# Rescheduling the attention steps among the up, cast and down steps of the static plan

A Trainium2 kernel in raw Bass, reviewed for correctness before it was run.

## The reference

~~~python
import numpy as np
import jax
import jax.numpy as jnp
def _softmax(x, axis=-1):
    return jax.nn.softmax(x, axis=axis)
def _gelu(x):
    return jax.nn.gelu(x, approximate=True)
def _silu(x):
    return jax.nn.silu(x)
def _sigmoid(x):
    return jax.nn.sigmoid(x)
def _layernorm(x, axis=-1, eps=1e-05):
    m = jnp.mean(x, axis=axis, keepdims=True)
    v = jnp.var(x, axis=axis, keepdims=True)
    return (x - m) / jnp.sqrt(v + eps)
def _scatter_add(tgt, idx, src, axis=0):
    return tgt.at[idx].add(src)
def _segment_sum(src, seg, n):
    return jax.ops.segment_sum(src, seg, n)
kernel_name = 'mk_prb_d1_jaxref_r8_4991f8'
def setup_inputs(seed: int=0):
    np.random.seed(seed)
    _w = jnp.asarray
    def _L0_attn_setup():
        import jax, jax.numpy as jnp
        import numpy as np
        D = 128
        N = 64
        EPS = 1e-06
        key = jax.random.key(seed)
        ks = jax.random.split(key, 10)
        sD = 1.0 / np.sqrt(D)
        sN = 1.0 / np.sqrt(N)
        x = jax.random.normal(ks[0], (8, 512, D), dtype=jnp.float32)
        A_log = jax.random.normal(ks[1], (N,), dtype=jnp.float32)
        WB = jax.random.uniform(ks[2], (N, D), jnp.float32, -sD, sD)
        bB = jax.random.uniform(ks[3], (N,), jnp.float32, -sD, sD)
        WC = jax.random.uniform(ks[4], (N, D), jnp.float32, -sD, sD)
        bC = jax.random.uniform(ks[5], (N,), jnp.float32, -sD, sD)
        Wd = jax.random.uniform(ks[6], (1, D), jnp.float32, -sD, sD)
        bd = jax.random.uniform(ks[7], (1,), jnp.float32, -sD, sD)
        Wo = jax.random.uniform(ks[8], (D, N), jnp.float32, -sN, sN)
        bo = jax.random.uniform(ks[9], (D,), jnp.float32, -sN, sN)
        return {'x': x, 'A_log': A_log, 'WB': WB, 'bB': bB, 'WC': WC, 'bC': bC, 'Wd': Wd, 'bd': bd, 'Wo': Wo, 'bo': bo}
    _L0_attn_in = _L0_attn_setup()
    def _L0_ffn_setup():
        import jax, jax.numpy as jnp
        import numpy as np
        from jax import lax
        DIM = 128
        INTER = 64
        N_EXPERTS = 16
        TOPK = 4
        ROUTE_SCALE = 2.5
        VOCAB = 4000
        def _silu_and_mul(gu):
            gate, up = jnp.split(gu, 2, axis=-1)
            return jax.nn.silu(gate) * up
        key = jax.random.key(seed)
        ks = jax.random.split(key, 8)
        x = jax.random.normal(ks[0], (2, 64, DIM), dtype=jnp.float32)
        input_ids = jax.random.randint(ks[1], (2, 64), 0, VOCAB)
        s = 0.02
        gate_w = jax.random.normal(ks[2], (N_EXPERTS, DIM), dtype=jnp.float32) * s
        gate_b = jax.random.normal(ks[3], (N_EXPERTS,), dtype=jnp.float32) * s
        w13 = jax.random.normal(ks[4], (N_EXPERTS, 2 * INTER, DIM), dtype=jnp.float32) * s
        w2 = jax.random.normal(ks[5], (N_EXPERTS, DIM, INTER), dtype=jnp.float32) * s
        w13_s = jax.random.normal(ks[6], (2 * INTER, DIM), dtype=jnp.float32) * s
        w2_s = jax.random.normal(ks[7], (DIM, INTER), dtype=jnp.float32) * s
        return {'x': x, 'input_ids': input_ids, 'gate_w': gate_w, 'gate_b': gate_b, 'w13': w13, 'w2': w2, 'w13_s': w13_s, 'w2_s': w2_s}
    _L0_ffn_in = _L0_ffn_setup()
    _d = {'L0_attn_x': _L0_attn_in['x'], 'L0_attn_A_log': _L0_attn_in['A_log'], 'L0_attn_WB': _L0_attn_in['WB'], 'L0_attn_bB': _L0_attn_in['bB'], 'L0_attn_WC': _L0_attn_in['WC'], 'L0_attn_bC': _L0_attn_in['bC'], 'L0_attn_Wd': _L0_attn_in['Wd'], 'L0_attn_bd': _L0_attn_in['bd'], 'L0_attn_Wo': _L0_attn_in['Wo'], 'L0_attn_bo': _L0_attn_in['bo'], 'L0_ffn_input_ids': _L0_ffn_in['input_ids'], 'L0_ffn_gate_w': _L0_ffn_in['gate_w'], 'L0_ffn_gate_b': _L0_ffn_in['gate_b'], 'L0_ffn_w13': _L0_ffn_in['w13'], 'L0_ffn_w2': _L0_ffn_in['w2'], 'L0_ffn_w13_s': _L0_ffn_in['w13_s'], 'L0_ffn_w2_s': _L0_ffn_in['w2_s']}
    _x0 = _d['L0_attn_x']
    _d['L0_attn_x'] = jax.random.normal(jax.random.fold_in(jax.random.key(seed), 1), (4, 512, 128), dtype=_x0.dtype)
    del _x0
    return _d
def reference(L0_attn_x, L0_attn_A_log, L0_attn_WB, L0_attn_bB, L0_attn_WC, L0_attn_bC, L0_attn_Wd, L0_attn_bd, L0_attn_Wo, L0_attn_bo, L0_ffn_input_ids, L0_ffn_gate_w, L0_ffn_gate_b, L0_ffn_w13, L0_ffn_w2, L0_ffn_w13_s, L0_ffn_w2_s):
    def _L0_attn_ref(x, A_log, WB, bB, WC, bC, Wd, bd, Wo, bo):
        import jax, jax.numpy as jnp
        import numpy as np
        D = 128
        N = 64
        EPS = 1e-06
        A = -jax.nn.softplus(A_log)
        B_t = jnp.einsum('bld,nd->bln', x, WB) + bB
        _C_proj = jnp.einsum('bld,nd->bln', x, WC) + bC
        Delta = jax.nn.softplus(jnp.einsum('bld,nd->bln', x, Wd) + bd)
        dA = jnp.exp(A * Delta)
        dB = (dA - 1.0) / (A + EPS) * B_t
        conv = jnp.cumprod(dA, axis=1)
        ones = jnp.ones_like(dA[:, :1, :])
        Ct = jnp.concatenate([ones, conv[:, :-1, :]], axis=1)
        z = dB / (Ct + EPS)
        s = jnp.cumsum(z, axis=1)
        X_state = Ct * s
        Y = jnp.einsum('bln,dn->bld', Ct * X_state, Wo) + bo
        return Y
    def _L0_ffn_ref(x, input_ids, gate_w, gate_b, w13, w2, w13_s, w2_s):
        import jax, jax.numpy as jnp
        import numpy as np
        from jax import lax
        DIM = 128
        INTER = 64
        N_EXPERTS = 16
        TOPK = 4
        ROUTE_SCALE = 2.5
        VOCAB = 4000
        def _silu_and_mul(gu):
            gate, up = jnp.split(gu, 2, axis=-1)
            return jax.nn.silu(gate) * up
        B, S, D = x.shape
        xt = x.reshape(-1, D)
        T = xt.shape[0]
        scores = jax.nn.sigmoid(xt.astype(jnp.float32) @ gate_w.T)
        biased = scores + gate_b
        _, idx = lax.top_k(biased, TOPK)
        w = jnp.take_along_axis(scores, idx, axis=-1)
        w = w / jnp.sum(w, axis=-1, keepdims=True)
        w = w * ROUTE_SCALE
        comb = jnp.zeros((T, N_EXPERTS), jnp.float32)
        comb = comb.at[jnp.arange(T)[:, None], idx].add(w)
        comb = comb.astype(x.dtype)
        def expert_body(y, args):
            w13_e, w2_e, c_e = args
            h = _silu_and_mul(xt @ w13_e.T)
            return (y + c_e[:, None] * (h @ w2_e.T), None)
        y, _ = lax.scan(expert_body, jnp.zeros_like(xt), (w13, w2, comb.T))
        y = y + _silu_and_mul(xt @ w13_s.T) @ w2_s.T
        return y.astype(x.dtype).reshape(B, S, D)
    x = L0_attn_x
    xn = _layernorm(x, axis=-1)
    x = x + _L0_attn_ref(xn, L0_attn_A_log, L0_attn_WB, L0_attn_bB, L0_attn_WC, L0_attn_bC, L0_attn_Wd, L0_attn_bd, L0_attn_Wo, L0_attn_bo) + _L0_ffn_ref(xn, L0_ffn_input_ids, L0_ffn_gate_w, L0_ffn_gate_b, L0_ffn_w13, L0_ffn_w2, L0_ffn_w13_s, L0_ffn_w2_s)
    return x
_drawn_inputs = setup_inputs
def setup_inputs(seed=0):
    import zlib
    import numpy as np
    out = dict(_drawn_inputs(seed))
    spreads = {}
    factors = {'L0_attn_A_log': 3.142,
     'L0_attn_bB': 8.0,
     'L0_attn_Wd': 5.953,
     'L0_ffn_gate_w': 8.0,
     'L0_ffn_gate_b': 8.0,
     'L0_ffn_w13': 8.0,
     'L0_ffn_w2': 8.0,
     'L0_ffn_w13_s': 8.0,
     'L0_ffn_w2_s': 8.0,
     'L0_attn_bo': 8.0}
    for name, (base, spread) in spreads.items():
        noise = np.random.default_rng([zlib.crc32(name.encode()), seed]).standard_normal(out[name].shape)
        drawn = base * np.exp(spread * noise) if base else spread * noise
        out[name] = jnp.asarray(drawn.astype(out[name].dtype))
    for name, factor in factors.items():
        out[name] = (out[name] * factor).astype(out[name].dtype)
    return out
~~~

## The kernel before

This version deadlocked:

~~~text
DeadlockException: Deadlock detected!
simulate(): machine quiescent with 14 timeline(s) still parked — deadlock:
  core 0 I-1250: parked on DeviceAcquire { device: Engine { engine: PE, component: WAIT_STAGE }, role: OTHER, parts: DeviceParts { mask: 65535, mode: 0 } }
  core 0 I-1250: parked on SemWait { wait: SyncWait { sync_type: semaphore, id: 145, ant_name: Some("h_done"), wait_mode: sem_ge_imm, wait_value: Some(9), wait_reg: None }, receive_overhead_ns: 29 }
  core 0 I-1252: parked on DeviceAcquire { device: Engine { engine: PE, component: WAIT_STAGE }, role: OTHER, parts: DeviceParts { mask: 65535, mode: 0 } }
  core 0 I-1253: parked on DeviceAcquire { device: Engine { engine: PE, component: WAIT_STAGE }, role: OTHER, parts: DeviceParts { mask: 65535, mode: 0 } }
  core 0 I-1254: parked on DeviceAcquire { device: Engine { engine: PE, component: WAIT_STAGE }, role: OTHER, parts: DeviceParts { mask: 65535, mode: 0 } }
  core 0 I-1257: parked on DeviceAcquire { device: Engine { engine: PE, component: WAIT_STAGE }, role: OTHER, parts: DeviceParts { mask: 65535, mode: 0 } }
  core 0 I-148: parked on SemWait { wait: SyncWait { sync_type: semaphore, id: 146, ant_name: Some("hh_done"), wait_mode: sem_ge_imm, wait_value: Some(9), wait_reg: None }, receive_overhead_ns: 8 }
  core 0 I-370: parked on SemWait { wait: SyncWait { sync_type: semaphore, id: 140, ant_name: Some("attn_done"), wait_mode: sem_ge_imm, wait_value: Some(1), wait_reg: None }, receive_overhead_ns: 4 }
[cut]
~~~

~~~python
from contextlib import ExitStack
import numpy as np
import concourse.bass as bass
from concourse import mybir
F32 = mybir.dt.float32
F32R = mybir.dt.float32r
BF16 = mybir.dt.bfloat16
ALU = mybir.AluOpType
ACT = mybir.ActivationFunctionType
AX_X = mybir.AxisListType.X
P = 128
BATCH, SEQ, D = 4, 512, 128
STATES = 64
EXPERTS, INTER, TOPK = 16, 64, 4
ROUTE_SCALE = 2.5
ATTN_EPS, LN_EPS = 1e-6, 1e-5
TILE = SEQ
TILES = BATCH
SUB = TILE // P
BLOCKS = TILES * SUB
PAIRS = EXPERTS // 2
STEPS = PAIRS + 1
GROUPS = BATCH // 2
ROUTE = EXPERTS + 2
PARTS = 3
ROW = EXPERTS + 1
KSEL = PARTS * ROW
TAKEN = -3.0e38
FILLER = -2.0e38
WIDE = EXPERTS + 8 - TOPK
C_ROUTE = 0
C_UP = C_ROUTE + ROUTE
C_SHARED = C_UP + PAIRS * 256
C_B = C_SHARED + 256
C_DOWN = C_B + 256
C_TAIL = C_DOWN + PAIRS * 128
C_END = C_TAIL + 256
LOADS = [(0, C_UP + 256), (C_UP + 256, C_UP + 4 * 256), (C_UP + 4 * 256, C_DOWN), (C_DOWN, C_END)]
PIECES = [(0, C_UP + 256)] + [(C_UP + 256 * e, C_UP + 256 * (e + 1)) for e in range(1, PAIRS)] + [
    (C_SHARED, C_DOWN), (C_DOWN, C_DOWN + 512), (C_DOWN + 512, C_TAIL), (C_TAIL, C_END)]
V_ALOG, V_BB, V_BO, V_BD, V_GB = 0, 1, 2, 3, 4
V_END = V_GB + EXPERTS
SELECTORS = PAIRS + 2
SILU_BUFS = 3
V_BUFS = 14
H_BUFS = 3
SPLIT_BUFS = 4
LEAD = 2
def piece_of(column):
    return next(n for n, (a, b) in enumerate(PIECES) if a <= column < b)
def load_of(piece):
    return next(n for n, (a, b) in enumerate(LOADS) if a <= PIECES[piece][0] < b)
def make_plan():
    plan = [("stats", 0), ("split", 0), ("norm", 0), ("stats", 1), ("turn", 0), ("split", 1), ("stats", 2),
            ("up", 0), ("stats", 3), ("split", 2), ("norm", 1), ("up", 1), ("split", 3), ("turn", 1), ("norm", 2),
            ("logits", 0), ("up", 2), ("split", 4), ("norm", 3), ("turn", 2), ("logits", 1), ("up", 3), ("turn", 3),
            ("split", 5), ("split", 6), ("logits", 2), ("up", 4), ("logits", 3), ("up", 5), ("split", 7),
            ("route", 0), ("up", 6), ("route", 1), ("up", 7), ("route", 2), ("split", 8), ("up", 8), ("route", 3),
            ("up", 9), ("route", 4), ("split", 9), ("up", 10), ("route", 5), ("split", 10), ("split", 11),
            ("spread", 0)]
    attention = [("delta", 0), ("delta", 1), ("decay", 0), ("bproj", 0), ("bproj", 1)]
    attention += [("attn", 10 * g + n) for g in range(GROUPS) for n in range(9)]
    down, cast = 0, 0
    total = TILES * STEPS
    for j in range(11, total + 1):
        if j < total:
            plan.append(("up", j))
        upto = min(total, (j - 10) * total // (total - 11)) if j < total else total
        while down < upto:
            while cast < min(total, down + 1 + LEAD) and (cast < j or j == total):
                plan.append(("cast", cast))
                cast += 1
            plan.append(("down", down))
            if down % STEPS == STEPS - 1:
                plan.append(("out", down // STEPS))
            down += 1
        if attention and j % 1 == 0:
            plan += attention[:2] if attention[0][0] != "attn" else attention[:1]
            attention = attention[2:] if attention[0][0] != "attn" else attention[1:]
    assert not attention
    order = [x for x in plan if x[0] in ("up", "cast") and x[1] % STEPS < PAIRS]
    for n, (what, k) in enumerate(order):
        if what == "up":
            ahead = sum(1 for w_, _ in order[:n] if w_ == "up") - sum(1 for w_, _ in order[:n] if w_ == "cast")
            assert ahead < V_BUFS
    return plan
def build(nc, x_rows, x_cols, weights, vectors, sel, ident, ident16, out):
    plan = make_plan()
    with ExitStack() as ctx:
        def sb(name, shape, dt=F32):
            return ctx.enter_context(nc.sbuf_tensor(name, shape, dt))
        def sem(name):
            return ctx.enter_context(nc.semaphore(name))
        xr = sb("xr", [P, BLOCKS, D])
        xt = sb("xt", [P, BATCH * SEQ])
        w = sb("w", [P, C_END])
        wh = sb("wh", [P, C_END], F32R)
        wl = sb("wl", [P, C_END], F32R)
        vec = sb("vec", [P, V_END])
        sels = sb("sels", [KSEL, SELECTORS, P], BF16)
        idf = sb("idf", [P, P])
        idb = sb("idb", [P, P], BF16)
        stats = sb("stats", [P, BLOCKS, 6])
        moments = sb("moments", [P, BLOCKS, 2])
        var_eps = sb("var_eps", [P, BLOCKS])
        neg_mean = sb("neg_mean", [P, BLOCKS])
        minus_half = sb("minus_half", [P, SUB])
        rstd = sb("rstd", [P, BLOCKS])
        xn = sb("xn", [P, BLOCKS, D])
        xh = sb("xh", [P, BATCH * SEQ], F32R)
        xl = sb("xl", [P, BATCH * SEQ], F32R)
        zb = sb("zb", [P, BLOCKS + 1])
        zabs = sb("zabs", [P, BLOCKS + 1])
        zexp = sb("zexp", [P, BLOCKS + 1])
        zln = sb("zln", [P, BLOCKS + 1])
        softplus = sb("softplus", [P, BLOCKS + 1])
        a_neg = sb("a_neg", [P, 1])
        a_eps = sb("a_eps", [P, 1])
        a_rec = sb("a_rec", [P, 1])
        bb_rec = sb("bb_rec", [P, 1])
        lexp = sb("lexp", [P, BLOCKS, EXPERTS])
        lexp1 = sb("lexp1", [P, BLOCKS, EXPERTS])
        scores = sb("scores", [P, BLOCKS, EXPERTS])
        biased = sb("biased", [P, BLOCKS, WIDE])
        top8 = sb("top8", [P, BLOCKS, 8])
        marked = sb("marked", [P, BLOCKS, WIDE])
        chosen = sb("chosen", [P, BLOCKS, EXPERTS])
        picked = sb("picked", [P, BLOCKS, EXPERTS])
        total = sb("total", [P, BLOCKS])
        total_rec = sb("total_rec", [P, BLOCKS])
        routed = sb("routed", [P, BLOCKS, ROW])
        rest1 = sb("rest1", [P, BLOCKS, ROW])
        rest2 = sb("rest2", [P, BLOCKS, ROW])
        routed16 = sb("routed16", [P, BLOCKS, PARTS, ROW], BF16)
        routed_t = sb("routed_t", [KSEL, BATCH * SEQ], BF16)
        silu = sb("silu", [P, SILU_BUFS, TILE])
        v = sb("v", [P, V_BUFS, TILE])
        h = sb("h", [P, H_BUFS, TILE])
        hh = sb("hh", [P, SPLIT_BUFS, TILE], F32R)
        hl = sb("hl", [P, SPLIT_BUFS, TILE], F32R)
        tail = sb("tail", [P, TILES, TILE])
        ones = sb("ones", [P, TILE])
        zeros = sb("zeros", [P, TILE])
        da = sb("da", [P, GROUPS, TILE])
        ct = sb("ct", [P, GROUPS, TILE + 1])
        ct_eps = sb("ct_eps", [P, GROUPS, TILE])
        ct_rec = sb("ct_rec", [P, GROUPS, TILE])
        bs = sb("bs", [P, GROUPS, TILE])
        db = sb("db", [P, GROUPS, TILE])
        z, s, state = ct_eps, da, bs
        y = sb("y", [P, 2, TILE])
        def bank(name):
            return ctx.enter_context(nc.psum_tensor(name, [P, TILE], F32))
        gate_ps = [bank("gate0"), bank("gate1")]
        up_ps = [bank("up0"), bank("up1")]
        cast_ps = bank("cast")
        y_ps = [bank("y0"), bank("y1")]
        misc_ps = bank("misc")
        turn_ps = [y_ps[0], y_ps[1], cast_ps, y_ps[0]]
        logits = misc_ps[:, 0:BLOCKS * ROUTE].rearrange("p (q r) -> p q r", r=ROUTE)
        spread_ps = [y_ps[1], misc_ps]
        pair_ps = [y_ps[1], misc_ps]
        x_in = [sem(f"x_in{b}") for b in range(TILES)]
        w_in = [sem(f"w_in{n}") for n in range(len(LOADS))]
        const_in = sem("const_in")
        xt_in = sem("xt_in")
        filled = sem("filled")
        var_done = sem("var_done")
        rstd_done = sem("rstd_done")
        norm_done = sem("norm_done")
        norm_pool = sem("norm_pool")
        turned = sem("turned")
        xh_done = sem("xh_done")
        xl_done = sem("xl_done")
        wh_done = sem("wh_done")
        wl_done = sem("wl_done")
        logits_done = sem("logits_done")
        zb_done = sem("zb_done")
        exp_done = sem("exp_done")
        act_step = sem("act_step")
        dve_step = sem("dve_step")
        pool_step = sem("pool_step")
        routed_done = sem("routed_done")
        spread_done = sem("spread_done")
        routed_t_done = sem("routed_t_done")
        delta_done = sem("delta_done")
        da_done = sem("da_done")
        b_done = sem("b_done")
        bs_done = sem("bs_done")
        ct_done = sem("ct_done")
        ct_eps_done = sem("ct_eps_done")
        db_done = sem("db_done")
        rec_done = sem("rec_done")
        z_done = sem("z_done")
        s_done = sem("s_done")
        state_done = sem("state_done")
        attn_done = sem("attn_done")
        up_done = sem("up_done")
        silu_done = sem("silu_done")
        v_done = sem("v_done")
        cast_done = sem("cast_done")
        h_done = sem("h_done")
        hh_done = sem("hh_done")
        hl_done = sem("hl_done")
        down_done = sem("down_done")
        y_done = sem("y_done")
        y_out = [sem("y_out0"), sem("y_out1")]
        block = ctx.enter_context(nc.Block())
        def pairs_before(k):
            return k // STEPS * PAIRS + min(k % STEPS, PAIRS)
        def cols(b):
            return slice(b * TILE, (b + 1) * TILE)
        def shared_half(b):
            return slice(64, 128) if b % 2 == 0 else slice(0, 64)
        def attn_half(b):
            return slice(0, 64) if b % 2 == 0 else slice(64, 128)
        @block.sync
        def _(sp):
            sp.dma_start(xr[:, 0:SUB, :], x_rows[:, 0:SUB, :]).then_inc(x_in[0], 16)
            for b in range(1, TILES):
                sp.dma_start(xr[:, b * SUB:(b + 1) * SUB, :],
                             x_rows[:, b * SUB:(b + 1) * SUB, :]).then_inc(x_in[b], 16)
                if b == 1:
                    sp.dma_start(vec[:], vectors).then_inc(const_in, 16)
                    sp.dma_start(sels[:], sel).then_inc(const_in, 16)
                    sp.dma_start(idb[:], ident16).then_inc(const_in, 16)
            sp.dma_start(xt[:], x_cols).then_inc(xt_in, 16)
            for b in range(TILES):
                sp.wait_ge(y_done, b + 1)
                sp.dma_start(out[:, cols(b)], y[:, b % 2, :]).then_inc(y_out[b % 2], 16)
            for n in range(2):
                sp.wait_ge(y_out[n], 16 * TILES // 2)
        @block.gpsimd
        def _(pool):
            steps = [0]
            def link(ins):
                steps[0] += 1
                ins.then_inc(pool_step, 1)
                pool.wait_ge(pool_step, steps[0])
            pool.memset(minus_half[:], -0.5).then_inc(filled, 1)
            pool.memset(ones[:], 1.0).then_inc(filled, 1)
            pool.memset(zeros[:], 0.0).then_inc(filled, 1)
            pool.memset(ct[:, :, 0:1], 1.0).then_inc(filled, 1)
            pool.memset(biased[:, :, EXPERTS:WIDE], FILLER).then_inc(filled, 1)
            pool.wait_ge(filled, 5)
            for what, n in plan:
                if what == "stats":
                    q = slice(n * SUB, (n + 1) * SUB)
                    pool.wait_ge(var_done, n + 1)
                    pool.tensor_tensor(rstd[:, q], var_eps[:, q], minus_half[:], ALU.pow).then_inc(rstd_done, 1)
                if what == "norm" and n > 0:
                    pool.wait_ge(rstd_done, n + 1)
                    for q in range(n * SUB, (n + 1) * SUB):
                        last = pool.tensor_scalar(xn[:, q, :], xr[:, q, :], neg_mean[:, q:q + 1],
                                                  rstd[:, q:q + 1], ALU.add, ALU.mult)
                    last.then_inc(norm_pool, 1)
                if what == "split":
                    a, b = PIECES[n]
                    pool.wait_ge(wh_done, n + 1)
                    pool.tensor_tensor(wl[:, a:b], w[:, a:b], wh[:, a:b].bitcast(F32),
                                       ALU.subtract).then_inc(wl_done, 1)
                if what == "attn" and n % 10 == 1:
                    g = n // 10
                    pool.wait_ge(ct_done, g + 1)
                    pool.tensor_scalar(ct_eps[:, g, :], ct[:, g, 0:TILE], ATTN_EPS, 1.0, ALU.add,
                                       ALU.mult).then_inc(ct_eps_done, 1)
                if what == "attn" and n % 10 == 6:
                    g = n // 10
                    pool.wait_ge(rec_done, 4 * (g + 1))
                    pool.wait_ge(db_done, g + 1)
                    pool.tensor_tensor(z[:, g, :], db[:, g, :], ct_rec[:, g, :], ALU.mult).then_inc(z_done, 1)
                if what == "attn" and n % 10 == 7:
                    g = n // 10
                    pool.wait_ge(s_done, g + 1)
                    pool.tensor_tensor(state[:, g, :], ct[:, g, 0:TILE], s[:, g, :],
                                       ALU.mult).then_inc(state_done, 1)
                if what == "cast":
                    b, e = divmod(n, STEPS)
                    pool.wait_ge(hh_done, n + 1)
                    if n >= SPLIT_BUFS:
                        pool.wait_ge(down_done, n - SPLIT_BUFS + 1)
                    src = h[:, pairs_before(n) % H_BUFS, :] if e < PAIRS else tail[:, b, :]
                    pool.tensor_tensor(hl[:, n % SPLIT_BUFS, :], src, hh[:, n % SPLIT_BUFS, :].bitcast(F32),
                                       ALU.subtract).then_inc(hl_done, 1)
        @block.scalar
        def _(act):
            steps = [0]
            def link(ins):
                steps[0] += 1
                ins.then_inc(act_step, 1)
                act.wait_ge(act_step, steps[0])
            for n, (a, b) in enumerate(LOADS):
                act.dma_start(w[:, a:b], weights[:, a:b]).then_inc(w_in[n], 16)
                if n == 0:
                    act.dma_start(idf[:], ident).then_inc(const_in, 16)
            act.preload_act_table_set("silu_and_others")
            for what, n in plan:
                if what == "split":
                    a, b = PIECES[n]
                    act.wait_ge(w_in[load_of(n)], 16)
                    act.activation(wh[:, a:b], w[:, a:b], ACT.Copy).then_inc(wh_done, 1)
                if what == "turn":
                    act.wait_ge(turned, n + 1)
                    act.activation(xh[:, cols(n)], turn_ps[n][:], ACT.Copy).then_inc(xh_done, 1)
                if what == "route" and n == 0:
                    act.preload_act_table_set("natural_log_exp_and_others")
                    act.wait_ge(zb_done, 1)
                    act.activation(lexp[:], logits[:, :, 0:EXPERTS], ACT.Exp, scale=-1.0).then_inc(exp_done, 1)
                    link(act.activation(zabs[:], zb[:], ACT.Abs))
                    link(act.activation(zexp[:], zabs[:], ACT.Exp, scale=-1.0))
                    act.activation(zln[:], zexp[:], ACT.Ln, bias=1.0).then_inc(exp_done, 1)
                    act.preload_act_table_set("silu_and_others")
                if what == "spread":
                    for m in range(2):
                        act.wait_ge(spread_done, m + 1)
                        act.activation(routed_t[:, 2 * m * TILE:(2 * m + 2) * TILE],
                                       spread_ps[m][:].bitcast(BF16)[0:KSEL, :], ACT.Copy).then_inc(routed_t_done, 1)
                if what == "decay":
                    act.preload_act_table_set("natural_log_exp_and_others")
                    for g in range(GROUPS):
                        act.wait_ge(delta_done, g + 1)
                        act.activation(da[:, g, :], pair_ps[g][:], ACT.Exp, scale=a_neg[:, 0:1]).then_inc(da_done, 1)
                    act.preload_act_table_set("silu_and_others")
                if what == "bproj":
                    act.wait_ge(b_done, n + 1)
                    act.activation(bs[:, n, :], pair_ps[n][:], ACT.Identity, bias=bb_rec[:, 0:1],
                                   scale=a_rec[:, 0:1]).then_inc(bs_done, 1)
                if what == "up":
                    b, e = divmod(n, STEPS)
                    act.wait_ge(up_done, n + 1)
                    if n >= SILU_BUFS:
                        act.wait_ge(v_done, n - SILU_BUFS + 1)
                    if e < PAIRS:
                        act.activation(silu[:, n % SILU_BUFS, :], gate_ps[n % 2][:], ACT.Silu).then_inc(silu_done, 1)
                    else:
                        act.activation(silu[shared_half(b), n % SILU_BUFS, :], gate_ps[n % 2][attn_half(b), :],
                                       ACT.Silu).then_inc(silu_done, 1)
                if what == "cast":
                    b, e = divmod(n, STEPS)
                    if e < PAIRS:
                        act.wait_ge(h_done, pairs_before(n) + 1)
                    else:
                        act.wait_ge(v_done, n + 1)
                        act.wait_ge(attn_done, b + 1)
                    if n >= SPLIT_BUFS:
                        act.wait_ge(down_done, n - SPLIT_BUFS + 1)
                    src = h[:, pairs_before(n) % H_BUFS, :] if e < PAIRS else tail[:, b, :]
                    act.activation(hh[:, n % SPLIT_BUFS, :], src, ACT.Copy).then_inc(hh_done, 1)
        @block.vector
        def _(dve):
            steps = [0]
            def link(ins):
                steps[0] += 1
                ins.then_inc(dve_step, 1)
                dve.wait_ge(dve_step, steps[0])
            for what, n in plan:
                if what == "stats":
                    dve.wait_ge(x_in[n], 16)
                    qs = range(n * SUB, (n + 1) * SUB)
                    for q in qs:
                        last = dve.bn_stats(stats[:, q, :], xr[:, q, :])
                    link(last)
                    for q in qs:
                        last = dve.bn_aggr(moments[:, q, :], stats[:, q, :])
                    link(last)
                    dve.tensor_scalar(neg_mean[:, qs.start:qs.stop], moments[:, qs.start:qs.stop, 0], -1.0, None,
                                      ALU.mult)
                    dve.tensor_scalar(var_eps[:, qs.start:qs.stop], moments[:, qs.start:qs.stop, 1], LN_EPS, None,
                                      ALU.add).then_inc(var_done, 1)
                if what == "norm" and n == 0:
                    dve.wait_ge(rstd_done, 1)
                    dve.wait_ge(var_done, 1)
                    for q in range(SUB):
                        last = dve.tensor_scalar(xn[:, q, :], xr[:, q, :], neg_mean[:, q:q + 1],
                                                 rstd[:, q:q + 1], ALU.add, ALU.mult)
                    last.then_inc(norm_done, 1)
                if what == "turn":
                    dve.wait_ge(xh_done, n + 1)
                    dve.tensor_tensor(xl[:, cols(n)], turn_ps[n][:], xh[:, cols(n)].bitcast(F32),
                                      ALU.subtract).then_inc(xl_done, 1)
                if what == "route" and n == 0:
                    dve.wait_ge(const_in, 64)
                    dve.wait_ge(logits_done, TILES)
                    dve.wait_ge(filled, 5)
                    dve.tensor_copy(zb[:, BLOCKS:BLOCKS + 1], vec[:, V_ALOG:V_ALOG + 1])
                    dve.tensor_scalar(zb[:, 0:BLOCKS], logits[:, :, EXPERTS], vec[:, V_BD:V_BD + 1], None,
                                      ALU.add).then_inc(zb_done, 1)
                if what == "route" and n == 1:
                    dve.wait_ge(exp_done, 1)
                    link(dve.tensor_scalar(lexp1[:], lexp[:], 1.0, None, ALU.add))
                    link(dve.reciprocal(scores[:], lexp1[:]))
                    link(dve.tensor_tensor(biased[:, :, 0:EXPERTS], scores[:],
                                           vec[:, None, V_GB:V_END].to_broadcast([P, BLOCKS, EXPERTS]), ALU.add))
                if what == "route" and n == 2:
                    for q in range(BLOCKS):
                        last = dve.max(top8[:, q, :], biased[:, q, 0:EXPERTS])
                    link(last)
                    link(dve.memset(top8[:, :, TOPK:8], FILLER))
                if what == "route" and n == 3:
                    for q in range(BLOCKS):
                        last = dve.match_replace(marked[:, q, :], top8[:, q, :], biased[:, q, :], TAKEN)
                    link(last)
                    link(dve.tensor_tensor(chosen[:], marked[:, :, 0:EXPERTS], biased[:, :, 0:EXPERTS],
                                           ALU.not_equal))
                if what == "route" and n == 4:
                    link(dve.tensor_tensor(picked[:], scores[:], chosen[:], ALU.mult))
                    link(dve.tensor_reduce(total[:], picked[:], AX_X, ALU.add))
                    link(dve.reciprocal(total_rec[:], total[:]))
                    link(dve.scalar_tensor_tensor(out=routed[:, :, 0:EXPERTS], in0=picked[:], scalar=ROUTE_SCALE,
                                                  in1=total_rec[:, :, None].to_broadcast([P, BLOCKS, EXPERTS]),
                                                  op0=ALU.mult, op1=ALU.mult))
                    dve.wait_ge(exp_done, 2)
                    link(dve.scalar_tensor_tensor(out=softplus[:], in0=zb[:], scalar=0.0, in1=zln[:], op0=ALU.max,
                                                  op1=ALU.add))
                    link(dve.tensor_copy(routed[:, :, EXPERTS], softplus[:, 0:BLOCKS]))
                if what == "route" and n == 5:
                    link(dve.tensor_copy(routed16[:, :, 0, :], routed[:]))
                    link(dve.tensor_tensor(rest1[:], routed[:], routed16[:, :, 0, :], ALU.subtract))
                    link(dve.tensor_copy(routed16[:, :, 1, :], rest1[:]))
                    link(dve.tensor_tensor(rest2[:], rest1[:], routed16[:, :, 1, :], ALU.subtract))
                    dve.tensor_copy(routed16[:, :, 2, :], rest2[:]).then_inc(routed_done, 1)
                    link(dve.tensor_scalar(a_neg[:], softplus[:, BLOCKS:BLOCKS + 1], -1.0, None, ALU.mult))
                    link(dve.tensor_scalar(a_eps[:], a_neg[:], ATTN_EPS, None, ALU.add))
                    link(dve.reciprocal(a_rec[:], a_eps[:]))
                    dve.tensor_tensor(bb_rec[:], vec[:, V_BB:V_BB + 1], a_rec[:], ALU.mult).then_inc(routed_done, 1)
                if what == "attn":
                    g, part = divmod(n, 10)
                    if part == 0:
                        dve.wait_ge(da_done, g + 1)
                        dve.tensor_tensor_scan(ct[:, g, 1:TILE + 1], da[:, g, :], zeros[:], 1.0, ALU.mult,
                                               ALU.add).then_inc(ct_done, 1)
                    if part == 1:
                        dve.wait_ge(bs_done, g + 1)
                        dve.scalar_tensor_tensor(out=db[:, g, :], in0=da[:, g, :], scalar=1.0, in1=bs[:, g, :],
                                                 op0=ALU.subtract, op1=ALU.mult).then_inc(db_done, 1)
                    if 2 <= part < 6:
                        c = slice((part - 2) * P, (part - 1) * P)
                        dve.wait_ge(ct_eps_done, g + 1)
                        dve.reciprocal(ct_rec[:, g, c], ct_eps[:, g, c]).then_inc(rec_done, 1)
                    if part == 7:
                        dve.wait_ge(z_done, g + 1)
                        dve.tensor_tensor_scan(s[:, g, :], ones[:], z[:, g, :], 0.0, ALU.mult,
                                               ALU.add).then_inc(s_done, 1)
                    if part == 8:
                        dve.wait_ge(state_done, g + 1)
                        for b in (2 * g, 2 * g + 1):
                            half = attn_half(b)
                            dve.tensor_tensor(tail[half, b, :], ct[half, g, 0:TILE], state[half, g, :],
                                              ALU.mult).then_inc(attn_done, 1)
                if what == "up":
                    b, e = divmod(n, STEPS)
                    dve.wait_ge(silu_done, n + 1)
                    if e < PAIRS:
                        dve.tensor_tensor(v[:, pairs_before(n) % V_BUFS, :], silu[:, n % SILU_BUFS, :],
                                          up_ps[n % 2][:], ALU.mult).then_inc(v_done, 1)
                    else:
                        half = shared_half(b)
                        dve.tensor_tensor(tail[half, b, :], silu[half, n % SILU_BUFS, :], gate_ps[n % 2][half, :],
                                          ALU.mult).then_inc(v_done, 1)
                if what == "cast" and n % STEPS < PAIRS:
                    i = pairs_before(n)
                    dve.wait_ge(cast_done, i + 1)
                    dve.wait_ge(v_done, n + 1)
                    if i >= H_BUFS:
                        k = next(k for k in range(n) if pairs_before(k) == i - H_BUFS and k % STEPS < PAIRS)
                        dve.wait_ge(hl_done, k + 1)
                    dve.tensor_tensor(h[:, i % H_BUFS, :], v[:, i % V_BUFS, :], cast_ps[:],
                                      ALU.mult).then_inc(h_done, 1)
                if what == "out":
                    dve.wait_ge(down_done, STEPS * (n + 1))
                    dve.wait_ge(xt_in, 16)
                    if n >= 2:
                        dve.wait_ge(y_out[n % 2], 16 * (n // 2))
                    dve.scalar_tensor_tensor(out=y[:, n % 2, :], in0=y_ps[n % 2][:], scalar=vec[:, V_BO:V_BO + 1],
                                             in1=xt[:, cols(n)], op0=ALU.add, op1=ALU.add).then_inc(y_done, 1)
        @block.tensor
        def _(pe):
            def product(dst, column, width, moving, first=True, last=True, lo_moving=None):
                h_, l_ = wh[:, column:column + width], wl[:, column:column + width]
                pe.matmul(dst, h_, moving, start=first, stop=False)
                pe.matmul(dst, l_, moving, start=False, stop=False)
                return pe.matmul(dst, h_, lo_moving, start=False, stop=last)
            for what, n in plan:
                if what == "turn":
                    if n == 0:
                        pe.wait_ge(const_in, 64)
                        pe.wait_ge(norm_done, 1)
                    else:
                        pe.wait_ge(norm_pool, n)
                    if n == 3:
                        pe.wait_ge(xl_done, 1)
                    for q in range(SUB):
                        last = pe.transpose(turn_ps[n][:, q * P:(q + 1) * P], xn[:, n * SUB + q, :], idf[:])
                    last.then_inc(turned, 1)
                if what == "logits":
                    pe.wait_ge(xl_done, n + 1)
                    pe.wait_ge(wl_done, 1)
                    r = slice(C_ROUTE, C_ROUTE + ROUTE)
                    for q in range(n * SUB, (n + 1) * SUB):
                        t = slice(q * P, (q + 1) * P)
                        pe.matmul(logits[:, q, :], xh[:, t], wh[:, r], start=True, stop=False)
                        pe.matmul(logits[:, q, :], xl[:, t], wh[:, r], start=False, stop=False)
                        last = pe.matmul(logits[:, q, :], xh[:, t], wl[:, r], start=False, stop=True)
                    last.then_inc(logits_done, 1)
                if what == "spread":
                    pe.wait_ge(routed_done, 1)
                    pe.wait_ge(xl_done, 2)
                    for m in range(2):
                        for q in range(BLOCKS // 2):
                            last = pe.transpose(spread_ps[m][:].bitcast(BF16)[0:KSEL, q * P:(q + 1) * P],
                                                routed16[:, m * BLOCKS // 2 + q, :, :].rearrange("p a r -> p (a r)"),
                                                idb[:])
                        last.then_inc(spread_done, 1)
                if what == "delta":
                    pe.wait_ge(routed_t_done, 2)
                    pe.matmul(pair_ps[n][:], sels[:, PAIRS, :], routed_t[:, cols(2 * n)], start=True, stop=False)
                    pe.matmul(pair_ps[n][:], sels[:, PAIRS + 1, :], routed_t[:, cols(2 * n + 1)], start=False,
                              stop=True).then_inc(delta_done, 1)
                if what == "bproj":
                    pe.wait_ge(da_done, n + 1)
                    pe.wait_ge(wl_done, piece_of(C_B) + 1)
                    for m in range(2):
                        c = cols(2 * n + m)
                        last = product(pair_ps[n][:], C_B + m * P, P, xh[:, c], first=m == 0, last=m == 1,
                                       lo_moving=xl[:, c])
                    last.then_inc(b_done, 1)
                if what == "up":
                    b, e = divmod(n, STEPS)
                    c = cols(b)
                    pe.wait_ge(xl_done, b + 1)
                    if n >= 2:
                        pe.wait_ge(v_done, n - 1)
                    if e < PAIRS:
                        pe.wait_ge(wl_done, piece_of(C_UP + 256 * e) + 1)
                        product(gate_ps[n % 2][:], C_UP + 256 * e, P, xh[:, c], lo_moving=xl[:, c])
                        last = product(up_ps[n % 2][:], C_UP + 256 * e + P, P, xh[:, c], lo_moving=xl[:, c])
                    else:
                        pe.wait_ge(wl_done, piece_of(C_SHARED) + 1)
                        last = product(gate_ps[n % 2][:], C_SHARED + (b % 2) * P, P, xh[:, c], lo_moving=xl[:, c])
                    last.then_inc(up_done, 1)
                if what == "cast" and n % STEPS < PAIRS:
                    b, e = divmod(n, STEPS)
                    i = pairs_before(n)
                    pe.wait_ge(routed_t_done, 2)
                    pe.wait_ge(xl_done, 3)
                    if i:
                        pe.wait_ge(h_done, i)
                    pe.matmul(cast_ps[:], sels[:, e, :], routed_t[:, cols(b)], start=True,
                              stop=True).then_inc(cast_done, 1)
                if what == "down":
                    b, e = divmod(n, STEPS)
                    pe.wait_ge(hl_done, n + 1)
                    if e == 0:
                        pe.wait_ge(wl_done, len(PIECES))
                        if b == 0:
                            pe.wait_ge(xl_done, 4)
                        if b == 1:
                            pe.wait_ge(bs_done, 1)
                        if b >= 2:
                            pe.wait_ge(y_done, b - 1)
                    column = C_DOWN + P * e if e < PAIRS else C_TAIL + P * (b % 2)
                    product(y_ps[b % 2][:], column, P, hh[:, n % SPLIT_BUFS, :], first=e == 0, last=e == PAIRS,
                            lo_moving=hl[:, n % SPLIT_BUFS, :]).then_inc(down_done, 1)
def layouts(a):
    zero = np.zeros((P, STATES), np.float32)
    x = a["L0_attn_x"].reshape(BATCH * SEQ, D)
    w13, w2 = a["L0_ffn_w13"], a["L0_ffn_w2"]
    gate_up = w13.reshape(PAIRS, 2, 2, INTER, D).transpose(4, 0, 2, 1, 3).reshape(D, PAIRS * 256)
    down = w2.reshape(PAIRS, 2, D, INTER).transpose(1, 3, 0, 2).reshape(P, PAIRS * D)
    gate_s, up_s = a["L0_ffn_w13_s"][:INTER].T, a["L0_ffn_w13_s"][INTER:].T
    wb, wo, w2_s, wd = a["L0_attn_WB"].T, a["L0_attn_Wo"].T, a["L0_ffn_w2_s"].T, a["L0_attn_Wd"].T
    weights = np.concatenate([
        a["L0_ffn_gate_w"].T, wd, wd, gate_up, gate_s, up_s, up_s, gate_s, wb, zero, zero, wb, down,
        np.concatenate([wo, w2_s]), np.concatenate([w2_s, wo])], axis=1)
    vectors = np.concatenate([
        np.tile(a["L0_attn_A_log"], 2)[:, None], np.tile(a["L0_attn_bB"], 2)[:, None], a["L0_attn_bo"][:, None],
        np.tile(a["L0_attn_bd"], P)[:, None], np.tile(a["L0_ffn_gate_b"][None, :], (P, 1))], axis=1)
    import ml_dtypes
    sel = np.zeros((KSEL, SELECTORS, P), np.float32)
    for part in range(PARTS):
        for e in range(EXPERTS):
            sel[part * ROW + e, e // 2, (e % 2) * INTER:(e % 2 + 1) * INTER] = 1
        sel[part * ROW + EXPERTS, PAIRS, 0:STATES] = 1
        sel[part * ROW + EXPERTS, PAIRS + 1, STATES:P] = 1
    return {
        "x_rows": x.reshape(BLOCKS, P, D).transpose(1, 0, 2),
        "x_cols": x.T,
        "weights": weights,
        "vectors": vectors,
        "sel": sel.astype(ml_dtypes.bfloat16),
        "ident": np.eye(P, dtype=np.float32),
        "ident16": np.eye(P, dtype=np.float32).astype(ml_dtypes.bfloat16),
    }
def kernel(**inputs):
    import concourse.bacc as bacc
    from concourse.bass_utils import run_bass_kernel_spmd
    arrays = {k: np.ascontiguousarray(v) for k, v in layouts({k: np.asarray(v) for k, v in inputs.items()}).items()}
    nc = bacc.Bacc("TRN2", target_bir_lowering=False, num_devices=1)
    args = [nc.dram_tensor(k, v.shape, mybir.dt.from_np(v.dtype), kind="ExternalInput").ap()
            for k, v in arrays.items()]
    out = nc.dram_tensor("out", (D, BATCH * SEQ), F32, kind="ExternalOutput").ap()
    build(nc, *args, out)
    result = run_bass_kernel_spmd(nc, [arrays], core_ids=[0]).results[0]["out"]
    return np.ascontiguousarray(result.T).reshape(BATCH, SEQ, D)
~~~

## The change

GpSimd, ScalarE, VectorE and TensorE walk one static plan, and each issues its own share of every step, with semaphores joining them. The change moves the attention chain earlier. Each round `j` now takes one prepared group from `attention`, right after `("up", j)` and ahead of that round's casts and downs. Delta, decay, both B projections and the first scan go in the first round, and group 0's remaining parts are packed into rounds 12 to 16. The purpose is that the attention half of `tail` is ready when the first tail cast needs it.

~~~diff
--- before.py
+++ after.py
@@ -57,15 +57,19 @@
             ("split", 5), ("split", 6), ("logits", 2), ("up", 4), ("logits", 3), ("up", 5), ("split", 7),
             ("route", 0), ("up", 6), ("route", 1), ("up", 7), ("route", 2), ("split", 8), ("up", 8), ("route", 3),
             ("up", 9), ("route", 4), ("split", 9), ("up", 10), ("route", 5), ("split", 10), ("split", 11),
             ("spread", 0)]
-    attention = [("delta", 0), ("delta", 1), ("decay", 0), ("bproj", 0), ("bproj", 1)]
-    attention += [("attn", 10 * g + n) for g in range(GROUPS) for n in range(9)]
+    attention = [[("delta", 0), ("delta", 1), ("decay", 0), ("bproj", 0), ("bproj", 1), ("attn", 0)]]
+    attention += [[("attn", 1), ("attn", 2)], [("attn", 3), ("attn", 4)], [("attn", 5), ("attn", 6)],
+                  [("attn", 7)], [("attn", 8)]]
+    attention += [[("attn", 10 + n)] for n in range(9)]
     down, cast = 0, 0
     total = TILES * STEPS
     for j in range(11, total + 1):
         if j < total:
             plan.append(("up", j))
+        if attention:
+            plan += attention.pop(0)
         upto = min(total, (j - 10) * total // (total - 11)) if j < total else total
         while down < upto:
             while cast < min(total, down + 1 + LEAD) and (cast < j or j == total):
                 plan.append(("cast", cast))
@@ -73,11 +77,8 @@
             plan.append(("down", down))
             if down % STEPS == STEPS - 1:
                 plan.append(("out", down // STEPS))
             down += 1
-        if attention and j % 1 == 0:
-            plan += attention[:2] if attention[0][0] != "attn" else attention[:1]
-            attention = attention[2:] if attention[0][0] != "attn" else attention[1:]
     assert not attention
     order = [x for x in plan if x[0] in ("up", "cast") and x[1] % STEPS < PAIRS]
     for n, (what, k) in enumerate(order):
         if what == "up":
~~~

## The check

The check is the build for the chip, then a run in the instruction-level simulator with its race detector on. The run must end, and the outputs must be finite and agree with the reference within bounds. The ways it can end:

A. it passes
B. a data race: two accesses to the same memory (SBUF, PSUM or DRAM) that nothing orders, a PSUM bank conflict among them
C. a semaphore race: a wait that different increments can meet, or an increment or clear that is not ordered with a wait and can change what the wait sees
D. deadlock or hang: instructions wait on each other for ever, whether the build finds the cycle, the simulator stops, or the run times out
E. NaN or inf turns up in an output or on the way
F. wrong values: finite, but they differ from the reference by more than the check allows
G. a read of memory that was never written or still holds another tile's data, or an access out of bounds
H. the build refuses the kernel: no space, an operand or instruction that the hardware rules do not allow, or a check of the builder such as low-precision accumulation
I. the chip stops the program with an error

## The review, before the run

**Plan order, traced with numbers.** `total` is 36 and `upto = (j - 10) * 36 // 25`, which gives 1, 2, 4, 5, 7, 8, 10 for j = 11 to 17. Casts run to `down + 1 + LEAD`, so cast numbers stay below `down + 3`.

- j=11: up 11, delta, decay, bproj, attn 0, casts 0–2, down 0.
- j=12: up 12, attn 1–2, cast 3, down 1.
- j=13: up 13, attn 3–4, casts 4–5, downs 2–3.
- j=14: up 14, attn 5–6, cast 6, down 4.
- j=15: up 15, attn 7, cast 7, down 5, **cast 8**, down 6.
- j=16: up 16, **attn 8**, cast 9, down 7.

Cast 8 is tile 0's tail step (`e == PAIRS`). ScalarE waits there on `act.wait_ge(attn_done, b + 1)`, that is, `attn_done >= 1`. Only VectorE's part 8 increments `attn_done`, and part 8 now stands one round later, behind up 16.

**The cycle.**
- ScalarE is parked in cast 8 and cannot issue the Silu of up 16.
- VectorE finishes attn 7 and cast 7, skips cast 8 (it handles only `n % STEPS < PAIRS`), and stops at up 16 on `dve.wait_ge(silu_done, n + 1)`, that is, 17. ScalarE has issued only 16.
- attn 8 lies behind that wait, so neither engine can move.

The others follow. GpSimd parks in cast 8 on `hh_done >= 9`. TensorE gets through up 16, cast 9, down 7 and up 17, then parks in cast 10 on `h_done >= 9`. These waits match the earlier report: `h_done` 9, `hh_done` 9, `attn_done` 1. The change shortened the distance but left attn 8 one round late.

**A second hole at the end of the plan.** At j=35, `upto` is 25*36//25 = 36, while the cast loop requires `cast < j`, so it stops after cast 34. Down 35 is still appended. At j=36 `down` is already 36, so the outer loop never runs and cast 35 is never emitted. `hl_done` would total 35, while down 35 waits for 36. Repairing the first cycle alone would therefore still leave a hang. The `order` assertion looks only at expert pairs, so it misses this tail cast.

**Checked and found safe.**
- Group 1's attention: attn 18 is at j=25 and cast 26 at j=28, so it is early enough. `assert not attention` holds: 15 groups over 26 rounds.
- `v` ring: at up 11 there are 10 products ahead, and then 8 at up 12, below `V_BUFS` = 14.
- Alias `z = ct_eps`: GpSimd overwrites it only after `rec_done >= 4 * (g + 1)`.
- Alias `s = da`: the scan waits on `z_done`, which follows `db_done` and, through `rec_done` and `ct_eps_done`, `ct_done`. Both readers of `da` are therefore past.
- Alias `state = bs`: written after `s_done`, which also follows `db_done`.
- Bank `pair_ps[0]` is `y1`: delta waits on `routed_t_done` 2, bproj on `da_done`, and tile 1's first down on `bs_done` 1.
- Bank `misc`: spread follows `routed_done`. VectorE read the delta column before that, and `exp_done` 2 follows ScalarE's read of the logits. bproj 1 waits for `da_done` 2.
- Bank `y0`: tile 0's first down waits on `xl_done` 4, after the last turn is read.
- `cast_ps`: rewritten only after `h_done >= i`. The `h` slots wait on `hl_done` of the cast three pairs back.
- Accumulation groups each own a bank. The logits blocks share one, but each completes before the next starts, so clearing the written bits costs nothing.
- Shapes, dtypes, allocations and numerics are untouched by the change.

**Least trusted place:** the entry `[("attn", 8)]` as its own round, one round after cast 8.

Chances: A 1%, B 2%, C 1%, D 94%, E 0.5%, F 0.5%, G 0.5%, H 0.5%, I 0%.

Forecast: D.

## The result

The version failed with a data race.

~~~text
RaceCondition: Single-core race (core 0)
READ(a_neg) without proper synchronization with prior op WRITE(a_neg) which is DVE instruction #110, but this READ is only synchronized with DVE instructions through #109.
Prior Instruction I-674 : DVE TensorScalarPtr out=[dt.float32@a_neg_set:[[1, 128], [1, 1]]] in=[dt.float32@softplus_set+16:[[17, 128], [1, 1]], -1] op0=AluOpType.mult reverse0=False op1=AluOpType.bypass reverse1=False apply_transpose=False is_tensor_scalar_addr=False is_scalar_tensor_tensor=False is_tensor_tensor_scan=False negate_second_output=False  update:S[dve_step]++1
Current Instruction I-328 : ACT Activation wait:S[delta_done]>=1 out=[dt.float32@da_set:[[1024, 128], [1, 512]]] in=[dt.float32@y1_set:[[512, 128], [1, 512]], 0, dt.float32@a_neg_set:[[1, 128], [1, 1]], 0] func=ActivationFunctionType.Exp  update:S[da_done]++1
~~~

## The repair

A later version passed the same check. Against the failing version:

~~~diff
--- before.py
+++ after.py
@@ -59,7 +59,7 @@
             ("up", 9), ("route", 4), ("split", 9), ("up", 10), ("route", 5), ("split", 10), ("split", 11),
             ("spread", 0)]
     attention = [[("delta", 0), ("delta", 1), ("decay", 0), ("bproj", 0), ("bproj", 1), ("attn", 0)]]
-    attention += [[("attn", 1), ("attn", 2)], [("attn", 3), ("attn", 4)], [("attn", 5), ("attn", 6)],
+    attention += [[("attn", 1), ("attn", 2), ("attn", 3)], [("attn", 4), ("attn", 5), ("attn", 6)],
                   [("attn", 7)], [("attn", 8)]]
     attention += [[("attn", 10 + n)] for n in range(9)]
     down, cast = 0, 0
@@ -69,7 +69,7 @@
             plan.append(("up", j))
         if attention:
             plan += attention.pop(0)
-        upto = min(total, (j - 10) * total // (total - 11)) if j < total else total
+        upto = min(j - LEAD, (j - 10) * total // (total - 11)) if j < total else total
         while down < upto:
             while cast < min(total, down + 1 + LEAD) and (cast < j or j == total):
                 plan.append(("cast", cast))
@@ -79,6 +79,7 @@
                 plan.append(("out", down // STEPS))
             down += 1
     assert not attention
+    assert plan.index(("attn", 8)) < plan.index(("cast", 8)) and plan.index(("attn", 18)) < plan.index(("cast", 26))
     order = [x for x in plan if x[0] in ("up", "cast") and x[1] % STEPS < PAIRS]
     for n, (what, k) in enumerate(order):
         if what == "up":
@@ -318,6 +319,7 @@
                                        spread_ps[m][:].bitcast(BF16)[0:KSEL, :], ACT.Copy).then_inc(routed_t_done, 1)
                 if what == "decay":
                     act.preload_act_table_set("natural_log_exp_and_others")
+                    act.wait_ge(routed_done, 2)
                     for g in range(GROUPS):
                         act.wait_ge(delta_done, g + 1)
                         act.activation(da[:, g, :], pair_ps[g][:], ACT.Exp, scale=a_neg[:, 0:1]).then_inc(da_done, 1)
~~~

## Which parts matter

Each of these was run through the same check:

- the repair without its part at lines 82 to 82 (from `order = [x for x in plan if x[0] in ("up", "cast") and x[1] % STEPS < `) of the failing version: passed the check
- only the part of the repair at lines 82 to 82 (from `order = [x for x in plan if x[0] in ("up", "cast") and x[1] % STEPS < `) of the failing version: was refused by the build ("AssertionError:  /   line 604, in kernel: build(nc, *args, out) /   line 90, in build: plan = make_plan()")
- only the part of the repair at lines 321 to 321 (from `for g in range(GROUPS):`) of the failing version: deadlocked ("DeadlockException: Deadlock detected! / simulate(): machine quiescent with 16 timeline(s) still parked — deadlock: /   core 0 I-1251: parked on DeviceAcquire { device: Engine { engine: PE, component: WAIT_STAGE }, role: OTHER, parts: DeviceParts { mask: 65535, mode: 0 } }")
- the repair without its part at lines 62 to 62 (from `attention += [[("attn", 1), ("attn", 2)], [("attn", 3), ("attn", 4)], `) of the failing version: was refused by the build ("AssertionError:  /   line 605, in kernel: build(nc, *args, out) /   line 90, in build: plan = make_plan()")
- the repair without its part at lines 72 to 72 (from `upto = min(total, (j - 10) * total // (total - 11)) if j < total else `) of the failing version: deadlocked ("DeadlockException: Deadlock detected! / simulate(): machine quiescent with 11 timeline(s) still parked — deadlock: /   core 0 I-1611: parked on DeviceAcquire { device: Engine { engine: PE, component: WAIT_STAGE }, role: OTHER, parts: DeviceParts { mask: 65535, mode: 0 } }")
- only the part of the repair at lines 62 to 62 (from `attention += [[("attn", 1), ("attn", 2)], [("attn", 3), ("attn", 4)], `) of the failing version: failed with a data race, as before

## Why

**The fault.** ScalarE's decay step reads `a_neg` with no wait that covers its write. In `route 5`, VectorE first issues `dve.tensor_copy(routed16[:, :, 2, :], rest2[:]).then_inc(routed_done, 1)`. It then issues `link(dve.tensor_scalar(a_neg[:], ...))`. `link` raises `dve_step`, on which only VectorE waits. The second `routed_done` increment comes three instructions later, on the `bb_rec` product, and no engine waits for it: the only wait is `pe.wait_ge(routed_done, 1)`.

**How far the chain reaches.**
- Decay waits on `delta_done`.
- TensorE's delta waits on `routed_t_done` 2, raised by ScalarE's spread copies.
- Those copies wait on `spread_done`, and TensorE's spread waits on `routed_done` 1.

The chain therefore ends at the `routed16` copy, directly before the `a_neg` write. This is the message's "only synchronized with DVE instructions through #109", with `a_neg` as #110.

The other waits in front of decay do not help. ScalarE's up 11 waits for `v_done` 9, and TensorE's up 11 for `v_done` 10. VectorE produces both before `route 5`.

**What the change removed.** In the earlier plan, round 11 emitted up 11, casts 0 to 2, down 0, and only then the two deltas; decay came in round 12. ScalarE's cast 0 waits on `h_done` 1, which VectorE raises after `route 5`. That wait ordered `a_neg` by accident. The new plan puts decay before cast 0. By the code, the bproj reads of `a_rec` and `bb_rec` lost their order in the same way; the run stopped before reporting them.

**The repair.** `act.wait_ge(routed_done, 2)` removes the race. The count reaches 2 only when `bb_rec` is done. The `a_neg`, `a_eps` and `a_rec` steps are each linked before it, so this one wait covers decay and, by ScalarE's program order, both bproj steps. It cures the fault and does not merely quiet the checker. With only this line the run got past the race and deadlocked.

**The other lines** concern two deadlocks that lay behind the race:
- The regrouping of `attention`. In the failing plan, cast 8 stands in round 15 and attn 8 in round 16, after up 16. ScalarE holds in cast 8 for `attn_done`. VectorE, which would raise it in attn 8, stands earlier at up 16, waiting for ScalarE's `silu_done` 17. Without the regrouping an assertion in `make_plan` refused the build; by the code it is the new one. With only the regrouping, the race was reported as before.
- `min(j - LEAD, ...)`. In the old plan round 35 gives `upto` 36 while `cast < j` stops at cast 34. Cast 35 is never emitted, and down 35 waits for `hl_done` 36. The repair without this line deadlocked, although the assertion on attn 8 and cast 8 held.
- The assertion is not needed; the repair without it passed.

**Not settled.** The deadlock messages printed for the partial repairs name no semaphore, so which wait each stopped at is read from the code. Both scheduling lines without the `routed_done` wait were not run; by the code the race would remain.

## On a chip

Nothing in the code guarantees that ScalarE sees the new `a_neg`, and the Trainium skill's architecture page calls unsynchronised concurrent access to the same memory a real hazard. The write is the very next VectorE instruction after the signalled one, and TensorE's spread transposes, ScalarE's spread copies and TensorE's delta matmuls lie before the read, so a stale value may be unlikely; no run on a chip is shown. By the code, the semaphore cycle behind the race would hang a chip as well.

## The review in hindsight

The forecast was D, and the failure was B. The cast 8 / attn 8 cycle and the missing cast 35 are in the code, and the repair has a line for each. Both lie behind the race, which fires when decay runs in round 11, well before round 15.

The miss is an omission beside an entry of the safe list that is right in itself: "Bank `pair_ps[0]` is `y1`: delta waits on `routed_t_done` 2, bproj on `da_done`". That step ordered the PSUM operand of the moved ScalarE instructions and stopped there. Their `[P, 1]` operands `a_neg`, `a_rec` and `bb_rec` appear nowhere in the review. The line "Shapes, dtypes, allocations and numerics are untouched by the change" says nothing about the ordering of moved reads.

Searching for waits on `routed_done` would have shown two increments and a single wait for 1. Comparing what ScalarE waits on before decay in the two plans would have shown that the `h_done` wait of cast 0 had dropped out.

## What to carry to other kernels

When a step moves earlier in a static plan, list every operand of each moved instruction, the per-partition scale and bias included, and find the wait that covers its writer. A read may have been ordered only by an unrelated wait that used to come first. An increment that no engine waits for, such as the second `routed_done` here, is a sign of such a gap. Finding a deadlock does not end the search: an instruction that runs before the cycle may fail first.
